# A change to a kernel

A Trainium2 kernel in raw Bass. Each change is traced through the code before it is run; then its result is given, and at the end why.

## The inputs

From the reference program:

~~~python
kernel_name = 'mk_adaln_d1_jaxref_r4_50fd78'
~~~

The reference program's inputs, by name, type and shape:

~~~text
L0_attn_x: float32 [8, 1024, 256]
L0_attn_W_q: float32 [256, 256]
L0_attn_W_k: float32 [256, 256]
L0_attn_W_v: float32 [256, 256]
L0_attn_W_o: float32 [256, 256]
L0_attn_W_down_kv: float32 [256, 64]
L0_attn_W_up_k: float32 [64, 256]
L0_attn_W_up_v: float32 [64, 256]
L0_ffn_w_gate: float32 [704, 256]
L0_ffn_w_up: float32 [704, 256]
L0_ffn_w_down: float32 [256, 704]
L0_c: float32 [8, 256]
L0_wmod: float32 [256, 1536]
~~~

## The kernel

This version passes the check below. Parts that the changes do not touch are left out, as marked.

~~~python
from contextlib import ExitStack
import concourse.bass as bass
from concourse import mybir
F32 = mybir.dt.float32
BF16 = mybir.dt.bfloat16
U32 = mybir.dt.uint32
ALU = mybir.AluOpType
ACT = mybir.ActivationFunctionType
AX = mybir.AxisListType
P = 128
B, S, D = 8, 1024, 256
H, HD, DL = 16, 16, 64
# ... lines 13 to 16 left out
TILES = S // P
HALF = 512
UH = 4
UNITS = H // UH
TERMS = 6
KROWS = TERMS * HD
# ... lines 23 to 26 left out
ROWS = KROWS + 3
TOEPLITZ = 2 * S - P
QUANT_STEPS = 10
# ... lines 30 to 37 left out
def setup_stage(nc, ctx, t, keep):
    st = ctx.enter_context(ExitStack())
    def sb(name, shape, dt):
        return st.enter_context(nc.sbuf_tensor(name, shape, dt))
    def sem(name):
        return st.enter_context(nc.semaphore(name))
# ... lines 44 to 50 left out
    mod_ps = st.enter_context(nc.psum_tensor("mod_ps", [P, HALF], F32))
    turn_ps = st.enter_context(nc.psum_tensor("turn_ps", [P, HALF], F32))
    down_ps = st.enter_context(nc.psum_tensor("down_ps", [P, HALF], F32))
# ... lines 54 to 57 left out
    block = st.enter_context(nc.Block())
    @block.sync
    def _(sp):
# ... lines 61 to 69 left out
        sp.dma_start(keep["ident"][:], t["ident"]).then_inc(weights_in, 16)
        sp.dma_start(wmod_lo[:], t["wmod"][:, 0:2 * D].rearrange("(k p) n -> p k n", p=P)).then_inc(weights_in, 16)
    @block.scalar
# ... lines 73 to 75 left out
    @block.tensor
    def _(pe):
# ... lines 78 to 85 left out
        for r in range(DC):
            for k in range(DC):
                mm = pe.transpose(turn_ps[:, (k * DC + r) * P:(k * DC + r + 1) * P],
                                  wkv[:, r, k * P:(k + 1) * P], keep["ident"][:])
# ... lines 90 to 96 left out
    @block.vector
    def _(dve):
# ... lines 99 to 110 left out
        nc.vector.tensor_scalar(keep["wq_s"][:], keep["wq"][:], float(D) ** -0.5, None, ALU.mult).then_inc(setup_done, 1)
        dve.wait_ge(setup_done, 4)
    st.close()
def project_stage(nc, ctx, t, keep):
    st = ctx.enter_context(ExitStack())
    TH = HALF // P
    BLOCKS = 8
    RING = 8
    def sb(name, shape, dt):
        return st.enter_context(nc.sbuf_tensor(name, shape, dt))
    def sem(name):
        return st.enter_context(nc.semaphore(name))
# ... lines 123 to 132 left out
    full = sb("full", [P, RING, HALF], F32)
    rest = sb("rest", [P, RING, HALF], F32)
    parts = sb("parts", [P, RING, 3, HALF], BF16)
    v_out = [sb(f"v_out{i}", [P, TH, H, VW], F32) for i in range(2)]
    xt_ps = st.enter_context(nc.psum_tensor("xt_ps", [P, DC, HALF], F32))
    q_ps = st.enter_context(nc.psum_tensor("q_ps", [P, DC, HALF], F32))
    lat_ps = st.enter_context(nc.psum_tensor("lat_ps", [P, HALF], F32))
    v_ps = st.enter_context(nc.psum_tensor("v_ps", [P, HALF], F32))
    k_ps = st.enter_context(nc.psum_tensor("k_ps", [P, DC, HALF], F32))
# ... lines 142 to 151 left out
    parts_free = [sem(f"parts_free{i}") for i in range(RING)]
    v_free = [sem(f"v_free{i}") for i in range(2)]
    block = st.enter_context(nc.Block())
# ... lines 155 to 157 left out
    @block.sync
    def _(sp):
# ... lines 160 to 165 left out
        def store(b, hf):
            for n in range(BLOCKS):
# ... lines 168 to 170 left out
                sp.dma_start(t["splits"][b, 2 * tensor + version, :, chunk * P:(chunk + 1) * P,
                                         hf * HALF:(hf + 1) * HALF].rearrange("t p c -> p t c"),
                             parts[:, n % RING]).then_inc(parts_free[n % RING], 16)
            sp.wait_ge(v_copied, 2 * (2 * b + hf) + 2)
            for u in range(UNITS):
                sp.dma_start(t["v"][b, u, :, hf * TH:(hf + 1) * TH, :],
                             v_out[hf][:, :, u * UH:(u + 1) * UH, :].rearrange("p t h c -> p t (h c)")
# ... lines 178 to 187 left out
        for i in range(RING):
            sp.wait_ge(parts_free[i], 16 * (1 + BLOCKS // RING * 2))
# ... lines 190 to 194 left out
        for i in range(RING):
            sp.wait_ge(parts_free[i], 16 * (1 + BLOCKS // RING * 2 * B))
        for i in range(2):
            sp.wait_ge(v_free[i], 16 * UNITS * (1 + B))
    @block.vector
    def _(dve):
        dve.sem_inc(x_free, 2)
        dve.sem_inc(q_free, 1)
        dve.sem_inc(k_free, 1)
# ... lines 204 to 216 left out
        def normalise(b, hf):
            h = 2 * b + hf
            dve.wait_ge(rstd_ready, h + 1)
            for i in range(TH):
                op = nc.vector.tensor_scalar(xhat[hf][:, i, :], x_in[hf][:, i, :], mean_var[:, i, 0:1],
                                             rstd[:, i:i + 1], ALU.subtract, ALU.mult)
                op.then_inc(xhat_ready, 1)
            dve.wait_ge(xhat_ready, TH * (h + 1))
            dve.sem_inc(x_free, 1)
        def splits(b, hf):
            h = 2 * b + hf
            def scaled(n):
# ... lines 229 to 231 left out
                op = nc.vector.tensor_tensor(full[:, n % RING, :], source[:, chunk, :],
                                             rows[:, version ^ tensor, hf * HALF:(hf + 1) * HALF], ALU.mult)
                op.then_inc(full_ready, 1)
                if n % 4 == 3:
                    dve.wait_ge(full_ready, BLOCKS * h + n + 1)
                    dve.sem_inc((q_free, k_free)[tensor], 1)
            def without_high(n):
                dve.wait_ge(high_ready, BLOCKS * h + n + 1)
                nc.vector.tensor_tensor(rest[:, n % RING, :], full[:, n % RING, :], parts[:, n % RING, 0, :],
# ... lines 241 to 259 left out
    @block.gpsimd
    def _(pool):
# ... lines 262 to 271 left out
        def low_parts(b, hf):
            for n in range(BLOCKS):
# ... lines 274 to 276 left out
                nc.gpsimd.tensor_tensor(parts[:, n % RING, 2, :], rest[:, n % RING, :], parts[:, n % RING, 1, :],
# ... lines 278 to 287 left out
    @block.tensor
    def _(pe):
        def turn(b, hf):
            h = 2 * b + hf
            pe.wait_ge(xhat_ready, TH * (h + 1))
            for i in range(TH):
                for k in range(DC):
                    mm = pe.transpose(xt_ps[:, k, i * P:(i + 1) * P], xhat[hf][:, i, k * P:(k + 1) * P],
                                      keep["ident"][:])
# ... lines 297 to 312 left out
        def project_kv(b, hf):
# ... lines 314 to 319 left out
            for i in range(TH):
                at = (v_ps, lat_ps)[i // 2][:, i % 2 * D:(i % 2 + 1) * D]
                mm = pe.matmul(at, lat_t[hf][:, i * P:(i + 1) * P], keep["wup_v"][:], start=True, stop=True)
                if i % 2 == 1:
                    mm.then_inc(v_ready, 1)
        def steps(b):
            for hf in range(2):
                project_q(b, hf)
                latent(b, hf)
                if later(b, hf, 1):
                    turn(*later(b, hf, 1))
                project_kv(b, hf)
        turn(0, 0)
# ... lines 333 to 335 left out
    @block.scalar
    def _(act):
        for i in range(RING):
            act.sem_inc(parts_free[i], 16)
        for i in range(2):
            act.sem_inc(v_free[i], 16 * UNITS)
        act.sem_inc(lat_free, 1)
        act.wait_ge(v_preset, 5)
        n_mod = DC * B
        def modulate(b, hf):
            h = 2 * b + hf
            count = held(act, h + 1)
            for k in range(DC):
                at = held(act, k * B + b)
# ... lines 350 to 352 left out
                nc.scalar.activation(h_t[hf][:, k, :], xt_ps[:, k, :], ACT.Identity,
                                     bias=keep["mod_cols"][:, bass.ds(at, 1)],
                                     scale=keep["mod_cols"][:, bass.ds(n_mod + at, 1)]).then_inc(h_ready, 1)
        def copy_latent(b, hf):
            h = 2 * b + hf
            act.wait_ge(lat_ready, h + 1)
            nc.scalar.activation(lat_t[hf][:], lat_ps[0:DL, :], ACT.Copy).then_inc(lat_copied, 1)
        def copy_v(b, hf):
            h = 2 * b + hf
            act.wait_ge(v_free[hf], 16 * UNITS * (b + 1))
            for i, bank in enumerate((v_ps, lat_ps)):
                act.wait_ge(v_ready, 2 * h + i + 1)
                nc.scalar.activation(
                    v_out[hf][:, 2 * i:2 * i + 2, :, 0:HD],
                    bank[:].rearrange("p (t h c) -> p t h c", t=2, h=H), ACT.Copy).then_inc(v_copied, 1)
            act.wait_ge(v_copied, 2 * (h + 1))
            act.sem_inc(lat_free, 1)
        def high(b, hf, n):
            h = 2 * b + hf
            act.wait_ge(full_ready, BLOCKS * h + n + 1)
            act.wait_ge(parts_free[n % RING], 16 * (BLOCKS // RING * h + n // RING + 1))
            nc.scalar.activation(parts[:, n % RING, 0, :], full[:, n % RING, :], ACT.Copy).then_inc(high_ready, 1)
        def middle(b, hf, n):
            act.wait_ge(rest_ready, BLOCKS * (2 * b + hf) + n + 1)
            nc.scalar.activation(parts[:, n % RING, 1, :], rest[:, n % RING, :], ACT.Copy).then_inc(middle_ready, 1)
# ... lines 378 to 392 left out
            steps(b)
        steps(B - 1)
    st.close()
def load_stack(sp, t, dst, terms, b, u, version, loaded):
    for n, part in enumerate(terms):
        sp.dma_start(dst[n * HD:(n + 1) * HD],
                     t["splits"][b, version, part, u * UH * HD:(u + 1) * UH * HD, :].rearrange(
                         "(h d) s -> d h s", d=HD)).then_inc(loaded, 16)
def attend_stage(nc, ctx, t, w):
    st = ctx.enter_context(ExitStack())
    STEPS = 16
    MAX_TILES = UH * TILES
    PER_STEP = MAX_TILES // STEPS
    AHEAD = MAX_TILES // 2
    DIAG = 4
    SCORE_TILES = STEPS * UH
# ... lines 409 to 414 stand in the diff
    def sb(name, shape, dt):
        return st.enter_context(nc.sbuf_tensor(name, shape, dt))
    def sem(name):
        return st.enter_context(nc.semaphore(name))
    low = [[first[0:ROWS]] + [sb(f"{n}_low{i}", [ROWS, UH, S], BF16) for i in range(1, UNITS)]
           for n, first in zip("qk", w["first_low"])]
    up = [[sb(f"{n}_up{i}", [ROWS, UH, S], BF16) for i in range(2)] for n in "qk"]
    v = [sb(f"v{i}", [P, TILES, UH, VW], F32) for i in range(2)]
    probs = sb("probs", [P, PROBS, UH, HALF], F32)
    diag = sb("diag", [P, 2, UH, P], F32)
    shift = sb("shift", [P, 2, UH, HALF], F32)
    toeplitz = w["toeplitz"]
    diag_decay = sb("diag_decay", [P, P], F32)
    unread = sb("unread", [P, 2, S], BF16)
    row_max = sb("row_max", [P, 2, UH * TILES], F32)
    max_rest = sb("max_rest", [P, UH * TILES], F32)
    max_parts = sb("max_parts", [P, 3, UH * TILES], BF16)
    max_turned = sb("max_turned", [3 * UH * TILES, P], BF16)
    max_whole = sb("max_whole", [UH * TILES, P], F32)
    ident_bf = sb("ident_bf", [P, P], BF16)
    out_t = sb("out_t", [P, OUTS, HALF], F32)
# ... lines 436 to 446 stand in the diff
    const_loaded, minus_ones_set, ident_ready = sem("const_loaded"), sem("minus_ones_set"), sem("ident_ready")
    low_loaded = [w["first_low_loaded"]] + [sem(f"low_loaded{i}") for i in range(1, UNITS)]
    up_loaded = [sem(f"up_loaded{i}") for i in range(2)]
    v_loaded = [sem(f"v_loaded{i}") for i in range(2)]
# ... lines 451 to 467 stand in the diff
        return 2 * DIAG * unit + sum(is_diagonal(j) for j in range(g))
    def steps_back(b, u, g, n):
        return (b, u, g - n) if g >= n else (b if u > 0 else b - 1, (u - 1) % UNITS, g - n + STEPS)
    def steps_on(b, u, g):
        return (b, u, g + 1) if g < STEPS - 1 else (b if u < UNITS - 1 else b + 1, (u + 1) % UNITS, 0)
    def tiles_of(b, u, g, last):
        later = 1 if g < STEPS // 2 else 2
        if last and later == 1 or isinstance(b, int) and UNITS * b + u + later >= UNITS * B:
# ... lines 476 to 481 stand in the diff
        def load_low(b, u):
            load_stack(sp, t, low[0][u], Q_TERMS, b, u, Q_LOW, low_loaded[u])
            load_stack(sp, t, low[1][u], K_TERMS, b, u, K_LOW, low_loaded[u])
        def load_up(b, u):
            load_stack(sp, t, up[0][u % 2], Q_TERMS, b, u, Q_UP, up_loaded[u % 2])
            load_stack(sp, t, up[1][u % 2], K_TERMS, b, u, K_UP, up_loaded[u % 2])
        def load_v(b, u):
            sp.dma_start(v[u % 2][:].rearrange("p k h c -> p k (h c)"), t["v"][b, u]).then_inc(v_loaded[u % 2], 16)
        def load_max_rows(unit, u):
            sp.wait_ge(max_turn_copied, 2 * (unit + 1))
            n = UH * TILES
            for q in (low[0][u], up[0][u % 2]):
                for i in range(3):
                    sp.dma_start(q[KROWS + i:KROWS + i + 1].rearrange("o h (c q) -> o (h c) q", q=P),
                                 max_turned[i * n:(i + 1) * n, :]).then_inc(max_rows_loaded, 16)
            if unit > 0:
                sp.wait_ge(shift_loaded[1], 16 * unit)
            sp.dma_start(t["max_whole"], max_whole[:]).then_inc(max_stored, 16)
        def load_shift(unit, hf):
            sp.wait_ge(max_stored, 16 * (unit + 1))
            if unit > 0:
                sp.wait_ge(diag_shifted, 2 * DIAG * (unit - 1) + DIAG * (hf + 1))
            sp.dma_start(shift[:, hf], t["max_whole"].rearrange("(h c) q -> h (c q)", c=TILES)[
                :, hf * HALF:(hf + 1) * HALF].unsqueeze(0).broadcast_to([P, UH, HALF])).then_inc(shift_loaded[hf], 16)
        def store_out(unit, hf):
            b, u, n = unit // UNITS, unit % UNITS, 2 * unit + hf
            queries = slice(hf * HALF, (hf + 1) * HALF)
            sp.wait_ge(out_copied, n + 1)
            for h in range(UH):
                sp.dma_start(t["attn_t"][b, u * UH + h, :, queries],
                             out_t[h * VW:h * VW + HD, n % OUTS, :]).then_inc(out_stored[n % OUTS], 16)
            sp.dma_start(t["sums"][b, u * UH:(u + 1) * UH, queries],
                         out_t[HD:P:VW, n % OUTS, :]).then_inc(out_stored[n % OUTS], 16)
# ... lines 515 to 522 stand in the diff
                if unit > 0:
                    sp.wait_ge(pv_done, STEPS * unit)
                load_v((unit + 1) // UNITS, (unit + 1) % UNITS)
            if unit > 0:
                store_out(unit - 1, 1)
            store_out(unit, 0)
            if nonlast:
                load_max_rows(unit + 1, (unit + 1) % UNITS)
                load_shift(unit + 1, 0)
            if unit + 3 < UNITS * B:
                load_low((unit + 3) // UNITS, (unit + 3) % UNITS)
        load_up(0, 0)
        load_v(0, 0)
        load_low(0, 1)
        load_low(0, 2)
        load_max_rows(0, 0)
        load_shift(0, 0)
        load_shift(0, 1)
        for at, source in enumerate((2, 5, 3, 4)):
            sp.dma_start(w["wmod_hi"][:, :, at, :], t["wmod"][:, source * D:(source + 1) * D].rearrange(
# ... lines 543 to 546 left out
                         (w["wgu"][0:LAST_I, full, :], t["w_gate"][full * P:FF, :]),
                         (w["wgu"][LAST_I:P, full, :], t["w_up"][0:P - LAST_I, :]),
                         (w["wgu"][:, full + 1:GC, :], t["w_up"][P - LAST_I:FF, :].rearrange("(k p) n -> p k n", p=P))):
            sp.dma_start(dst, src).then_inc(weights_loaded, 16)
        for unit in range(UNITS * B):
            step(unit)
        store_out(UNITS * B - 1, 1)
        for i in range(OUTS):
            sp.wait_ge(out_stored[i], 16 * OUT_STORES * 2 * UNITS * B // OUTS)
    @block.gpsimd
    def _(pool):
        for i in range(UNITS):
            nc.gpsimd.memset(low[1][i][KROWS:KROWS + 3], -1.0).then_inc(minus_ones_set, 1)
        for i in range(2):
            nc.gpsimd.memset(up[1][i][KROWS:KROWS + 3], -1.0).then_inc(minus_ones_set, 1)
        pool.wait_ge(const_loaded, 16)
# ... lines 563 to 576 stand in the diff
            nc.gpsimd.tensor_tensor(diag[:, g % 2], diag[:, g % 2], shift[:, hf, :, at:at + P],
                                    ALU.subtract).then_inc(diag_shifted, 1)
        def unit_steps(unit):
            for g in range(DIAG):
                if unit < LATE:
                    decay_diagonal(unit, g)
                shift_diagonal(unit, g)
            for g in range(TILES + DIAG, STEPS):
                if unit < LATE:
                    decay_diagonal(unit, g)
                shift_diagonal(unit, g)
        for unit in range(UNITS * B):
            unit_steps(unit)
# ... lines 590 to 595 stand in the diff
                if i == 0:
                    pe.wait_ge(low_loaded[u], 16 * 2 * TERMS * (b + 1))
                bank_was_free(pe, maxima_done, unit, MAX_TILES, i)
            h, qb = i // TILES, i % TILES
            mm = pe.matmul(max_ps[:, i % 2, half * HALF:(half + 1) * HALF], low[0][u][0:KROWS, h, qb * P:(qb + 1) * P],
                           low[1][u][0:KROWS, h, half * HALF:(half + 1) * HALF], start=True, stop=True)
            if half == 1:
# ... lines 603 to 641 stand in the diff
            if g == 0:
                pe.wait_ge(v_loaded[u % 2], 16 * (unit // 2 + 1))
            if kb == 0:
# ... lines 645 to 651 stand in the diff
            mm.then_inc(pv_done, 1)
        def unit_steps(b, u, first, last):
            unit = UNITS * b + u
            for g in range(STEPS):
                ahead = tiles_of(b, u, g, last)
                for h, halves in enumerate(((0,), (1, 2), (3,), ())):
                    scores(b, u, g, h)
                    if ahead:
                        for j in halves:
# ... lines 661 to 667 stand in the diff
        def max_tiles(u, n):
            for i in range(n):
                for half in range(2):
                    max_tile(0, u, i, half)
        max_tiles(0, MAX_TILES)
        pe.wait_ge(minus_ones_set, UNITS + 2)
        turn_maxima(0)
        max_tiles(1, AHEAD)
        diagonals(0, 0, 0)
        for u in range(UNITS):
            unit_steps(0, u, u == 0, False)
        for b in range(1, B - 1):
            for u in range(UNITS):
                unit_steps(b, u, False, False)
        for u in range(UNITS):
            unit_steps(B - 1, u, False, u == UNITS - 1)
        for g in range(STEPS - LAG, STEPS):
            values(B - 1, UNITS - 1, g)
    @block.scalar
    def _(act):
        def copy_out(unit, hf):
            n = 2 * unit + hf
            act.wait_ge(pv_done, TILES * (n + 1))
            if n >= OUTS:
# ... lines 692 to 712 stand in the diff
            unit = UNITS * b + u
            last = unit == UNITS * B - 1
            for g in range(STEPS):
                if not (first and g < PROBS):
# ... lines 717 to 730 stand in the diff
        for b in range(1, B):
            for u in range(UNITS):
                unit_steps(b, u, False)
        diagonal_exp(B - 1, UNITS - 1, STEPS - 1)
        copy_out(UNITS * B - 1, 1)
    @block.vector
    def _(dve):
        nc.vector.tensor_copy(ident_bf[:], w["ident"][:]).then_inc(ident_ready, 1)
        dve.wait_ge(const_loaded, 16)
        def maxima(b, u, i):
            at = S - P - i % TILES * P
            count = held(dve, MAX_TILES * (UNITS * b + u) + i + 1)
            dve.wait_ge(const_loaded, 16)
            dve.wait_ge(max_scores_ready, count)
            nc.vector.tensor_tensor_reduce(unread[:, i % 2, :], max_ps[:, i % 2, :], toeplitz[:, at:at + S],
                                           1.0, -3.0e38, ALU.mult, ALU.max,
                                           row_max[:, u % 2, i:i + 1]).then_inc(maxima_done, 1)
        def split_maxima(b, u, part):
            unit, whole = UNITS * b + u, row_max[:, u % 2]
            if part == 0:
                dve.wait_ge(maxima_done, MAX_TILES * (unit + 1))
                nc.vector.tensor_copy(max_parts[:, 0, :], whole).then_inc(max_parts_ready, 1)
            elif part == 1:
                dve.wait_ge(max_parts_ready, 3 * unit + 1)
                nc.vector.tensor_tensor(max_rest[:], whole, max_parts[:, 0, :],
                                        ALU.subtract).then_inc(max_rest_ready, 1)
                nc.vector.tensor_tensor(max_parts[:, 1, :], whole, max_parts[:, 0, :],
                                        ALU.subtract).then_inc(max_parts_ready, 1)
            else:
                dve.wait_ge(max_rest_ready, unit + 1)
# ... lines 761 to 779 stand in the diff
        FREE_STEPS = STEPS + STEPS // 2
        def round_weights(step):
            pieces = len(weights) * QUANT_STEPS
# ... lines 783 to 790 stand in the diff
                              weight_scale).then_inc(weight_step, 1)
        def unit_steps(b, u, last):
            unit = UNITS * b + u
            following = (b, u + 1) if u < UNITS - 1 else (b + 1, 0)
            for g in range(STEPS):
                ahead = tiles_of(b, u, g, last)
                for i in range(PER_STEP):
                    if ahead:
# ... lines 799 to 806 stand in the diff
                    round_weights(STEPS * (u - UNITS) + g + FREE_STEPS)
        for i in range(MAX_TILES):
# ... lines 809 to 815 stand in the diff
            unit_steps(0, u, False)
        for b in range(1, B - 1):
            for u in range(UNITS):
                unit_steps(b, u, False)
        for u in range(UNITS):
            unit_steps(B - 1, u, u == UNITS - 1)
        dve.wait_ge(weight_step, QUANT_STEPS * len(weights))
        dve.wait_ge(wmod_loaded, 16 * 4)
    st.close()
def in_blocks(v):
    return v.rearrange("p (n c) -> p n c", c=FP4_BLOCK)
def by_block(v):
    return v.unsqueeze(2).broadcast_to([P, v.shape[-1], FP4_BLOCK])
def quantise_step(nc, step, x, buf, scale_part):
    width = x.shape[-1]
    n = width // FP4_BLOCK
# ... lines 832 to 835 left out
    if step == 1:
        return nc.vector.tensor_scalar(scale, amax, 1.0 / 6.0, 1e-12, ALU.mult, ALU.max)
    if step == 2:
        return nc.vector.reciprocal(inverse, scale)
    if step == 3:
        return nc.vector.tensor_scalar(lowered, inverse, 1.0 - 2.0 ** -24, None, ALU.mult)
    if step == 4:
        return nc.vector.tensor_tensor(in_blocks(unit_x), in_blocks(x), by_block(lowered), ALU.mult)
    if step == 5:
        return nc.vector.tensor_scalar(magic.bitcast(U32), unit_x.bitcast(U32), 0x7F800000, None, ALU.bitwise_and)
    if step == 6:
        return nc.vector.tensor_scalar(magic, magic, 1.0, 1.5 * 2.0 ** 22, ALU.max, ALU.mult)
# ... lines 848 to 851 left out
    return nc.vector.tensor_tensor(in_blocks(x), in_blocks(unit_x), by_block(scale), ALU.mult)
def scale_step(nc, step, x, unit_x, scale_part, floor):
# ... lines 854 to 857 left out
    if step == 1:
        return nc.vector.scalar_tensor_tensor(scale, amax, 1.0 / 6.0, floor[:, 0:n], ALU.mult, ALU.max)
    if step == 2:
        return nc.vector.reciprocal(inverse, scale)
    return nc.vector.scalar_tensor_tensor(in_blocks(unit_x), in_blocks(x), 1.0 - 2.0 ** -24, by_block(inverse),
                                          ALU.mult, ALU.mult)
def feed_setup_stage(nc, ctx, t, w):
    st = ctx.enter_context(ExitStack())
    def sb(name, shape, dt):
        return st.enter_context(nc.sbuf_tensor(name, shape, dt))
    def sem(name):
        return st.enter_context(nc.semaphore(name))
# ... lines 870 to 879 left out
    row_ps = st.enter_context(nc.psum_tensor("row_ps", [P, 2, 2, HALF], F32))
    mod_ps = st.enter_context(nc.psum_tensor("wmod_ps", [P, 2, HALF], F32))
    turn_ps = st.enter_context(nc.psum_tensor("wturn_ps", [P, 2, HALF], F32))
# ... lines 883 to 887 left out
    block = st.enter_context(nc.Block())
    MOD_STEPS, SCALINGS = 6, 3
    GU_GROUPS = [(k, j) for k in range(DC) for j in range(0, GC, 4)]
    @block.sync
# ... lines 892 to 897 left out
    @block.gpsimd
    def _(pool):
        nc.gpsimd.tensor_copy(select[:], w["ident"][0:B, 0:B].unsqueeze(2).broadcast_to([B, B, P])
                              ).then_inc(select_ready, 1)
    @block.tensor
    def _(pe):
# ... lines 904 to 910 left out
        for i in range(IC):
# ... lines 912 to 914 left out
            for k in range(DC):
                mm = pe.transpose(turn_ps[0:r, n % 2, k * P:(k + 1) * P], wdn[:, k, i * P:i * P + r], w["ident"][:])
            mm.then_inc(w_turned, 1)
            n += 1
        for k, j0 in GU_GROUPS:
            pe.wait_ge(w_copied, n - 1)
            for j in range(j0, min(j0 + 4, GC)):
                mm = pe.transpose(turn_ps[:, n % 2, (j - j0) * P:(j - j0 + 1) * P], wgu[:, j, k * P:(k + 1) * P],
                                  w["ident"][:])
# ... lines 924 to 937 left out
    @block.scalar
    def _(act):
        def copy_rows(b):
            act.wait_ge(rows_ready, b + 1)
            nc.scalar.activation(w["rows"][:, b].rearrange("p a n -> p (a n)"), row_ps[:, b % 2, 1, :],
                                 ACT.Copy).then_inc(rows_copied, 1)
        n = 0
        for i in range(IC):
            r = P if i < IC - 1 else LAST_I
            act.wait_ge(w_turned, n + 1)
            nc.scalar.activation(wd_t[0:r, i, :], turn_ps[0:r, n % 2, 0:D], ACT.Copy).then_inc(w_copied, 1)
            n += 1
        for k, j0 in GU_GROUPS:
            j1 = min(j0 + 4, GC)
            act.wait_ge(w_turned, n + 1)
            nc.scalar.activation(w["wgu_t"][:, k, j0 * P:j1 * P], turn_ps[:, n % 2, 0:(j1 - j0) * P],
                                 ACT.Copy).then_inc(w_copied, 1)
# ... lines 955 to 957 left out
    @block.vector
    def _(dve):
        dve.wait_ge(mod_ready, 1)
        gates = mod_ps[0:B, 0, :].rearrange("p (a n) -> p a n", a=2)
        nc.vector.tensor_scalar(sign[:], gates, 0.0, 2.0, ALU.is_ge, ALU.mult).then_inc(mod_step, 1)
# ... lines 963 to 965 left out
        nc.vector.tensor_scalar(mod[:, 3, :], mod_ps[0:B, 1, D:2 * D], -1.0, -1.0, ALU.mult, ALU.add).then_inc(mod_step, 1)
        dve.wait_ge(mod_step, 4)
        nc.vector.tensor_tensor(size[:], gates, sign[:], ALU.mult).then_inc(mod_step, 1)
        dve.wait_ge(mod_step, 5)
        nc.vector.scalar_tensor_tensor(mod[:, 0:2, :], size[:], 0.25, sign[:], ALU.max, ALU.mult).then_inc(mod_step, 1)
# ... lines 971 to 975 left out
        for b in range(B):
            dve.wait_ge(rows_ready, b + 1)
            ga, gb = row_ps[:, b % 2, 0, 0:D], row_ps[:, b % 2, 0, D:2 * D]
            nc.vector.tensor_tensor(w["wo_g"][:, b], wo[:], ga.unsqueeze(1).broadcast_to([P, DC, D]),
                                    ALU.mult).then_inc(gated, 1)
            nc.vector.tensor_tensor(w["wd_g"][:, b, 0:full], wd_t[:, 0:full, :],
                                    gb.unsqueeze(1).broadcast_to([P, full, D]), ALU.mult).then_inc(gated, 1)
            nc.vector.tensor_tensor(w["wd_g"][0:LAST_I, b, full], wd_t[0:LAST_I, full, :], gb[0:LAST_I],
                                    ALU.mult).then_inc(gated, 1)
        dve.wait_ge(gated, SCALINGS * B)
    st.close()
def feed_stage(nc, ctx, t, w):
    st = ctx.enter_context(ExitStack())
# ... lines 989 to 999 left out
    def sb(name, shape, dt):
        return st.enter_context(nc.sbuf_tensor(name, shape, dt))
    def sem(name):
        return st.enter_context(nc.semaphore(name))
# ... lines 1004 to 1028 left out
    gu_ps = st.enter_context(nc.psum_tensor("gu_ps", [P, 3 * HALF], F32))
    turn_ps = st.enter_context(nc.psum_tensor("fturn_ps", [P, HALF], F32))
    out_ps = st.enter_context(nc.psum_tensor("fout_ps", [P, HALF], F32))
    down_ps = st.enter_context(nc.psum_tensor("fdown_ps", [P, HALF], F32))
    hid_ps = st.enter_context(nc.psum_tensor("hid_ps", [P, 2 * HALF], F32))
# ... lines 1034 to 1049 left out
    block = st.enter_context(nc.Block())
# ... lines 1051 to 1061 left out
    @block.sync
    def _(sp):
        def load(b, i):
# ... lines 1065 to 1072 left out
            for k in range(DC):
                sp.dma_start(inverse_in[i % 4][:, k, :], t["inverse"][b, k * heads:(k + 1) * heads, tokens].unsqueeze(
                    1).broadcast_to([heads, HD, P])).then_inc(tile_loaded[i % 4], 16)
# ... lines 1076 to 1081 left out
    @block.tensor
    def _(pe):
# ... lines 1084 to 1100 left out
        def turn_hidden(b, i):
            pe.wait_ge(hid_done, TILES * b + i + 1)
            pe.wait_ge(hid_copied, 2 * (TILES * b + i))
            for c in range(IC):
                rows = P if c < IC - 1 else LAST_I
                mm = pe.transpose(hid_ps[0:rows, c * P:(c + 1) * P], hid[i % 2][:, c * P:c * P + rows], w["ident"][:])
            mm.then_inc(hid_turned, 1)
        def turn_input(b, i):
# ... lines 1109 to 1111 left out
            for k in range(DC):
                mm = pe.transpose(turn_ps[:, k * P:(k + 1) * P], h2[i % 4][:, k * P:(k + 1) * P],
                                  w["ident"][:])
# ... lines 1115 to 1136 left out
    @block.scalar
    def _(act):
        for i in range(2):
            act.sem_inc(y_free[i], 16)
        def copy_turned(b, i):
            act.wait_ge(h2_turned, TILES * b + i + 1)
            nc.scalar.activation(turned[i % 2][:].rearrange("p k n -> p (k n)"), turn_ps[:, 0:DC * P],
                                 ACT.Copy).then_inc(turned_copied, 1)
# ... lines 1145 to 1151 left out
        def normalise(b, i):
# ... lines 1153 to 1157 left out
            nc.scalar.activation(normed[:], centred[:], ACT.Copy, scale=rstd[:]).then_inc(normed_ready, 1)
# ... lines 1159 to 1178 left out
        def copy_hidden(b, i):
# ... lines 1180 to 1182 left out
            nc.scalar.activation(hid_t[i % 2][:, 0:full, :].rearrange("p c n -> p (c n)"),
                                 hid_ps[:, 0:full * P], ACT.Copy).then_inc(hid_copied, 1)
            nc.scalar.activation(hid_t[i % 2][0:LAST_I, full, :], hid_ps[0:LAST_I, full * P:(full + 1) * P],
                                 ACT.Copy).then_inc(hid_copied, 1)
# ... lines 1187 to 1189 left out
        def iteration(b, i):
            if tile_at(b, i, MODULATE):
                normalise(*tile_at(b, i, MODULATE))
            if tile_at(b, i, TURN_INPUT):
                copy_turned(*tile_at(b, i, TURN_INPUT))
# ... lines 1195 to 1209 left out
    @block.gpsimd
    def _(pool):
# ... lines 1212 to 1217 left out
        def normalise_attention(b, i):
# ... lines 1219 to 1223 left out
            nc.gpsimd.tensor_tensor(attn[i % 2][:], attn_in[i % 4][:], inverse_in[i % 4][:],
                                    ALU.mult).then_inc(attn_ready, 1)
# ... lines 1226 to 1228 left out
        def modulate(b, i):
# ... lines 1230 to 1235 left out
            nc.gpsimd.tensor_tensor(scaled[:], normed[:], w["rows"][:, b, 1, :], ALU.mult).then_inc(scaled_ready, 1)
# ... lines 1237 to 1239 left out
        def input_product(b, i):
            n = TILES * b + i
            pool.wait_ge(h2_step, H2_STEPS * (n + 1))
            nc.gpsimd.tensor_tensor(in_blocks(h2[i % 4][:]), in_blocks(h2_buf[i % 2][0][:]),
                                    by_block(h2_scale[i % 2][:, 1, :]), ALU.mult).then_inc(h2_done, 1)
        def hidden_product(b, i):
# ... lines 1246 to 1250 left out
            nc.gpsimd.tensor_tensor(in_blocks(hid[i % 2][:]), in_blocks(unit_x[:]),
                                    by_block(hid_scale[i % 2][:, 1, :]), ALU.mult).then_inc(hid_done, 1)
# ... lines 1253 to 1264 left out
    @block.vector
    def _(dve):
        dve.sem_inc(down_free, 1)
# ... lines 1268 to 1304 left out
        def hidden(b, i):
# ... lines 1306 to 1309 left out
            nc.vector.tensor_tensor(hid[i % 2][:], gu_ps[:, FF:GU], silu[:], ALU.mult).then_inc(hid_ready, 1)
# ... lines 1311 to 1353 left out
def block_kernel(nc, x, wq, wk, wv, wo, w_down_kv, w_up_k, w_up_v, w_gate, w_up, w_down, c, wmod,
                 ident, decay_rows, toeplitz, diag_decay, out, stages="spaf"):
    t = {"x": x, "wq": wq, "wk": wk, "wv": wv, "wo": wo, "w_down_kv": w_down_kv, "w_up_k": w_up_k,
         "w_up_v": w_up_v, "w_gate": w_gate, "w_up": w_up, "w_down": w_down, "c": c, "wmod": wmod,
         "ident": ident, "decay_rows": decay_rows, "toeplitz": toeplitz,
         "diag_decay": diag_decay, "out": out}
    t["splits"] = nc.dram_tensor("splits", (B, 4, 3, D, S), BF16, kind="Internal").ap()
    t["v"] = nc.dram_tensor("v_padded", (B, UNITS, P, TILES, UH * VW), F32, kind="Internal").ap()
# ... lines 1362 to 1364 left out
    t["max_whole"] = nc.dram_tensor("max_whole_dram", (UH * TILES, P), F32, kind="Internal").ap()
    with ExitStack() as ctx:
        def sb(stack, name, shape, dt=F32):
            return stack.enter_context(nc.sbuf_tensor(name, shape, dt))
        w = {"ident": sb(ctx, "ident_sb", [P, P]), "silu_c": sb(ctx, "silu_c", [P, DC, B]),
             "wgu": sb(ctx, "wgu", [P, GC, D]), "wdn": sb(ctx, "wdn", [P, DC, FF]),
             "wmod_hi": sb(ctx, "wmod_hi", [P, DC, 4, D])}
        with ExitStack() as middle:
            w["first_low"] = [sb(middle, n + "_low0", [P, UH, S], BF16) for n in "qk"]
# ... lines 1374 to 1395 left out
def constants():
# ... lines 1397 to 1402 left out
    return {
        "ident": np.eye(P, dtype=np.float32),
        "decay_rows": np.ascontiguousarray(np.broadcast_to(rows.astype(np.float32), (P, 2, S))),
        "toeplitz": np.exp(-2.0 * decay * np.maximum(ahead, 0)).astype(np.float32),
        "diag_decay": np.exp(-2.0 * decay * np.maximum(behind, 0)).astype(np.float32),
# ... lines 1408 to 1423 left out
~~~

## The check

Each version is built for the chip and then run in the instruction-level simulator with its race detector on. The run must end, and the outputs must be finite and agree with the reference within bounds. A version can fail by a data race, a semaphore race, a deadlock, NaN or inf, wrong values, a read of memory that it has not written, or a refusal by the build. The simulator fills memory that was never written with NaN and refuses most reads of bytes that still belong to an earlier tile. The race detector takes semaphore waits and drains, with what follows from them, as order. Queue order serves between TensorE's matmuls and transposes, except in the row-tile case below; on another engine it does not order a compute instruction's write after an earlier compute instruction's read, whatever the distance. It also counts as data races, when nothing orders them, two engines on one PSUM bank and 32-partition quadrant, reads included; two matmuls from different row tiles of one tiling mode into one bank and quadrant; and two Pool instructions in which different Q7 cores both read or both write the same 16 partitions, the cores being counted from each operand's start partition. A wait on an engine's compute instruction covers its earlier compute instructions. Most reads of SBUF or PSUM bytes last written under another tensor's name are refused, padding included.

## Change 1, to the kernel above

~~~diff
--- before.py
+++ after.py
@@ -409,6 +409,7 @@
     LAG = 2
     PROBS = 4
     DIAG_EXP = 1
+    RING = 3
     LATE = UNITS * B - 2
     OUTS = 4
     OUT_STORES = UH + 1
@@ -436,11 +437,8 @@
     weight_buf = [first[:].rearrange("p h s -> p (h s)").bitcast(F32) for first in w["first_low"]]
     weight_scale = weight_buf[0][:, GU:GU + 4 * (GU // FP4_BLOCK)].rearrange("p (a n) -> p a n", a=4)
     max_ps = st.enter_context(nc.psum_tensor("max_ps", [P, 2, S], F32))
-    score_ps = st.enter_context(nc.psum_tensor("score_ps", [P, 2, HALF], F32))
-    side_ps = st.enter_context(nc.psum_tensor("side_ps", [P, UH, P], F32))
+    score_ps = st.enter_context(nc.psum_tensor("score_ps", [P, RING, HALF], F32))
     pv_ps = st.enter_context(nc.psum_tensor("pv_ps", [P, HALF], F32))
-    turned_max = side_ps[0:3 * UH * TILES, 0, 0:P // 2].bitcast(BF16)
-    turned_whole = side_ps[0:UH * TILES, 1, :]
     weights_loaded, weight_step = sem("weights_loaded"), sem("weight_step")
     wmod_loaded = sem("wmod_loaded")
     max_stored, shift_loaded = sem("max_stored"), [sem(f"shift_loaded{i}") for i in range(2)]
@@ -451,17 +449,31 @@
     max_rows_loaded = sem("max_rows_loaded")
     max_scores_ready, max_parts_ready, max_rest_ready = (
         sem("max_scores_ready"), sem("max_parts_ready"), sem("max_rest_ready"))
-    max_turn_ready, max_turn_copied = sem("max_turn_ready"), sem("max_turn_copied")
-    scores_ready, pv_done = sem("scores_ready"), sem("pv_done")
-    diag_ready, diag_copied, diag_decayed, diag_shifted, diag_exp_done = (
-        sem("diag_ready"), sem("diag_copied"), sem("diag_decayed"), sem("diag_shifted"), sem("diag_exp_done"))
+    max_turn_copied = sem("max_turn_copied")
+    ring_ready, ring_drained, pv_done = sem("ring_ready"), sem("ring_drained"), sem("pv_done")
+    diag_decayed, diag_shifted, diag_exp_done = sem("diag_decayed"), sem("diag_shifted"), sem("diag_exp_done")
     out_copied = sem("out_copied")
     out_stored = [sem(f"out_stored{i}") for i in range(OUTS)]
-    maxima_done, exp_done = sem("maxima_done"), sem("exp_done")
+    maxima_done = sem("maxima_done")
     block = st.enter_context(nc.Block())
+    def ring_order_table():
+        return {tile: i for i, tile in enumerate(ring_order())}
     def bank_was_free(eng, done, unit, per_unit, i):
         if not (isinstance(unit, int) and per_unit * unit + i < 2):
             eng.wait_ge(done, per_unit * unit + i - 1)
+    def ring_order():
+        yield "turn", 0
+        yield "diagonal", 0, 0
+        for unit in range(UNITS * B):
+            for g in range(STEPS):
+                for h in range(UH):
+                    yield "score", unit, g, h
+                    if h == 1 and g < STEPS - 1 and is_diagonal(g + 1):
+                        yield "diagonal", unit, g + 1
+                    if h == 1 and g == STEPS - 1 and unit < UNITS * B - 1:
+                        yield "diagonal", unit + 1, 0
+                if g == 9 and unit < UNITS * B - 1:
+                    yield "turn", unit + 1
     def is_diagonal(g):
         return g % TILES // DIAG == g // TILES
     def diagonals_before(unit, g):
@@ -476,6 +488,7 @@
             return None
         first = (g * PER_STEP + AHEAD) % MAX_TILES
         return (b, u + later, first) if u + later < UNITS else (b + 1, (u + later) % UNITS, first)
+    ring_at = ring_order_table()
     @block.sync
     def _(sp):
         sp.dma_start(diag_decay[:], t["diag_decay"]).then_inc(const_loaded, 16)
@@ -515,8 +528,7 @@
         def step(unit):
             nonlast = unit < UNITS * B - 1
             if unit > 0:
-                sp.wait_ge(exp_done, SCORE_TILES * unit)
-                sp.wait_ge(diag_copied, 2 * DIAG * unit)
+                sp.wait_ge(ring_drained, ring_at["score", unit, 0, 0])
                 load_shift(unit, 1)
             if nonlast:
                 load_up((unit + 1) // UNITS, (unit + 1) % UNITS)
@@ -563,14 +575,14 @@
         pool.wait_ge(minus_ones_set, UNITS + 2)
         def decay_diagonal(unit, g):
             n = diagonals_before(unit, g)
-            pool.wait_ge(diag_copied, n + 1)
+            pool.wait_ge(ring_drained, ring_at["diagonal", unit, g] + 1)
             if n > 0:
                 pool.wait_ge(diag_shifted, n)
             nc.gpsimd.tensor_tensor(diag[:, g % 2], diag[:, g % 2], diag_decay[:].unsqueeze(1).broadcast_to([P, UH, P]),
                                     ALU.mult).then_inc(diag_decayed, 1)
         def shift_diagonal(unit, g):
             n, hf, at = diagonals_before(unit, g), g // TILES, g % DIAG * P
-            pool.wait_ge(diag_copied if unit >= LATE else diag_decayed, n + 1)
+            pool.wait_ge(diag_decayed, n + 1)
             if n > 0:
                 pool.wait_ge(diag_shifted, n)
             pool.wait_ge(shift_loaded[hf], 16 * (unit + 1))
@@ -590,6 +602,11 @@
     @block.tensor
     def _(pe):
         pe.wait_ge(ident_ready, 1)
+        def ring_free(*tile):
+            at = ring_at[tile]
+            if at >= RING:
+                pe.wait_ge(ring_drained, at - RING + 1)
+            return at % RING
         def max_tile(b, u, i, half):
             unit = UNITS * b + u
             if half == 0:
@@ -603,39 +620,37 @@
                 mm.then_inc(max_scores_ready, 1)
         def turn_maxima(unit):
             pe.wait_ge(max_parts_ready, 3 * (unit + 1))
-            if unit > 0:
-                pe.wait_ge(diag_copied, 2 * DIAG * unit - DIAG)
-            pe.transpose(turned_max, max_parts[:].rearrange("p t n -> p (t n)"), ident_bf[:])
-            pe.transpose(turned_whole, row_max[:, unit % 2], w["ident"][:]).then_inc(max_turn_ready, 1)
+            bank = score_ps[:, ring_free("turn", unit), :]
+            pe.transpose(bank[0:3 * UH * TILES, 0:P // 2].bitcast(BF16),
+                         max_parts[:].rearrange("p t n -> p (t n)"), ident_bf[:])
+            pe.transpose(bank[0:UH * TILES, P:2 * P], row_max[:, unit % 2], w["ident"][:]).then_inc(ring_ready, 1)
         def scores(b, u, g, h):
             hf, kb = g // TILES, g % TILES
-            unit, i = UNITS * b + u, UH * g + h
+            unit = UNITS * b + u
             if g == 0 and h == 0:
                 pe.wait_ge(up_loaded[u % 2], 16 * 2 * TERMS * (2 * b + u // 2 + 1))
                 pe.wait_ge(max_rows_loaded, 16 * 6 * (unit + 1))
             q0, q1 = hf * HALF, (hf + 1) * HALF
             turn = max(q0, min(kb * P, q1))
             ks = slice(kb * P, (kb + 1) * P)
-            bank_was_free(pe, exp_done, unit, SCORE_TILES, i)
+            slot = ring_free("score", unit, g, h)
             if turn > q0:
-                mm = pe.matmul(score_ps[:, i % 2, 0:turn - q0], up[1][u % 2][:, h, ks],
+                mm = pe.matmul(score_ps[:, slot, 0:turn - q0], up[1][u % 2][:, h, ks],
                                up[0][u % 2][:, h, q0:turn], start=True, stop=True)
             if is_diagonal(g):
                 turn += P
             if q1 > turn:
-                mm = pe.matmul(score_ps[:, i % 2, turn - q0:HALF], low[1][u][:, h, ks],
+                mm = pe.matmul(score_ps[:, slot, turn - q0:HALF], low[1][u][:, h, ks],
                                low[0][u][:, h, turn:q1], start=True, stop=True)
-            mm.then_inc(scores_ready, 1)
+            mm.then_inc(ring_ready, 1)
         def diagonals(b, u, g):
             unit, kb = UNITS * b + u, g % TILES
             ks = slice(kb * P, (kb + 1) * P)
-            if g == 0 and unit == 0 or g == TILES + DIAG and unit < UNITS * B - 1:
-                pe.wait_ge(max_turn_copied, 2 * (unit + 1 + (g > 0)))
-            pe.wait_ge(diag_copied, diagonals_before(unit, g))
+            slot = ring_free("diagonal", unit, g)
             for h in range(UH):
-                mm = pe.matmul(side_ps[:, h, :], low[1][u][0:KROWS, h, ks], low[0][u][0:KROWS, h, ks],
+                mm = pe.matmul(score_ps[:, slot, h * P:(h + 1) * P], low[1][u][0:KROWS, h, ks], low[0][u][0:KROWS, h, ks],
                                start=True, stop=True)
-            mm.then_inc(diag_ready, 1)
+            mm.then_inc(ring_ready, 1)
         def values(b, u, g):
             hf, kb = g // TILES, g % TILES
             unit = UNITS * b + u
@@ -645,7 +660,7 @@
                 pe.wait_ge(out_copied, 2 * unit + hf)
             if is_diagonal(g):
                 pe.wait_ge(diag_exp_done, diagonals_before(unit, g + 1))
-            pe.wait_ge(exp_done, SCORE_TILES * unit + UH * (g + 1))
+            pe.wait_ge(ring_drained, ring_at["score", unit, g, UH - 1] + 1)
             for h in range(UH):
                 mm = pe.matmul(pv_ps[h * VW:(h + 1) * VW, :], v[u % 2][:, kb, h, :], probs[:, g % PROBS, h, :],
                                start=(kb == 0), stop=(kb == TILES - 1))
@@ -661,7 +676,8 @@
                             max_tile(ahead[0], ahead[1], ahead[2] + j // 2, j % 2)
                     if h == 1 and is_diagonal((g + 1) % STEPS) and not (last and g == STEPS - 1):
                         diagonals(*steps_on(b, u, g))
-                if not (first and g < LAG):
+                if g % 2 == 1 and not (first and g < LAG):
+                    values(*steps_back(b, u, g, LAG + 1))
                     values(*steps_back(b, u, g, LAG))
                 if g == 9 and not last:
                     turn_maxima(unit + 1)
@@ -692,21 +708,37 @@
                 act.wait_ge(out_stored[n % OUTS], 16 * OUT_STORES * (n // OUTS))
             nc.scalar.activation(out_t[:, n % OUTS, :], pv_ps[:], ACT.Copy).then_inc(out_copied, 1)
         def exp(unit, g, h):
-            i = UH * g + h
-            first = P if is_diagonal(g) and g % DIAG == 0 else 0
-            end = HALF - P if is_diagonal(g) and g % DIAG == DIAG - 1 else HALF
-            act.wait_ge(scores_ready, SCORE_TILES * unit + i + 1)
-            nc.scalar.activation(probs[:, g % PROBS, h, first:end], score_ps[:, i % 2, first:end],
-                                 ACT.Exp).then_inc(exp_done, 1)
+            at = ring_at["score", unit, g, h]
+            block = g % DIAG * P
+            pieces = [(0, block), (block + P, HALF)] if is_diagonal(g) else [(0, HALF)]
+            act.wait_ge(ring_ready, at + 1)
+            for first, end in pieces:
+                if first < end:
+                    op = nc.scalar.activation(probs[:, g % PROBS, h, first:end], score_ps[:, at % RING, first:end],
+                                              ACT.Exp)
+            op.then_inc(ring_drained, 1)
         def copy_diagonal(b, u, g):
-            n = diagonals_before(UNITS * b + u, g)
-            act.wait_ge(diag_ready, n + 1)
+            n, at = diagonals_before(UNITS * b + u, g), ring_at["diagonal", UNITS * b + u, g]
+            act.wait_ge(ring_ready, at + 1)
             if n >= 2:
                 act.wait_ge(diag_exp_done, n - 1)
-            nc.scalar.activation(diag[:, g % 2], side_ps[:], ACT.Copy).then_inc(diag_copied, 1)
+            nc.scalar.activation(diag[:, g % 2].rearrange("p h n -> p (h n)"), score_ps[:, at % RING, :],
+                                 ACT.Copy).then_inc(ring_drained, 1)
+        def copy_turned(unit):
+            at = ring_at["turn", unit]
+            bank = score_ps[:, at % RING, :]
+            act.wait_ge(ring_ready, at + 1)
+            if unit > 0:
+                act.wait_ge(max_rows_loaded, 16 * 6 * unit)
+                act.wait_ge(max_stored, 16 * unit)
+            nc.scalar.activation(max_turned[:], bank[0:3 * UH * TILES, 0:P // 2].bitcast(BF16),
+                                 ACT.Copy).then_inc(max_turn_copied, 1)
+            nc.scalar.activation(max_whole[:], bank[0:UH * TILES, P:2 * P], ACT.Copy).then_inc(max_turn_copied, 1)
+            act.wait_ge(max_turn_copied, 2 * (unit + 1))
+            act.sem_inc(ring_drained, 1)
         def diagonal_exp(b, u, g):
             unit, at = UNITS * b + u, g % DIAG * P
-            act.wait_ge(exp_done, SCORE_TILES * unit + UH * (g + 1))
+            act.wait_ge(ring_drained, ring_at["score", unit, g, UH - 1] + 1)
             act.wait_ge(diag_shifted, diagonals_before(unit, g + 1))
             nc.scalar.activation(probs[:, g % PROBS, :, at:at + P], diag[:, g % 2], ACT.Exp).then_inc(diag_exp_done, 1)
         def unit_steps(b, u, first):
@@ -717,14 +749,17 @@
                     act.wait_ge(pv_done, STEPS * unit + g - PROBS + 1)
                 for h in range(UH):
                     exp(unit, g, h)
+                    if h == 0 and g == 2 and not first:
+                        copy_out(unit - 1, 1)
+                    if h == 0 and g == TILES + 2:
+                        copy_out(unit, 0)
+                    if h == 1 and is_diagonal((g + 1) % STEPS) and not (last and g == STEPS - 1):
+                        copy_diagonal(*steps_on(b, u, g))
                     if h == DIAG_EXP and not (first and g == 0) and is_diagonal((g - 1) % STEPS):
                         diagonal_exp(*steps_back(b, u, g, 1))
-                if is_diagonal((g + 1) % STEPS) and unit + (g == STEPS - 1) < LATE:
-                    copy_diagonal(*steps_on(b, u, g))
-                if g == 1 and not first:
-                    copy_out(unit - 1, 1)
-                if g == TILES + 1:
-                    copy_out(unit, 0)
+                if g == 9 and not last:
+                    copy_turned(unit + 1)
+        copy_turned(0)
         copy_diagonal(0, 0, 0)
         for u in range(UNITS):
             unit_steps(0, u, u == 0)
@@ -761,19 +796,10 @@
                 dve.wait_ge(max_parts_ready, 3 * unit + 2)
                 nc.vector.tensor_tensor(max_parts[:, 2, :], max_rest[:], max_parts[:, 1, :],
                                         ALU.subtract).then_inc(max_parts_ready, 1)
-        def copy_turned(unit):
-            dve.wait_ge(max_turn_ready, unit + 1)
-            dve.wait_ge(max_rows_loaded, 16 * 6 * unit)
-            if unit > 0:
-                dve.wait_ge(max_stored, 16 * unit)
-            nc.vector.tensor_copy(max_turned[:], turned_max).then_inc(max_turn_copied, 1)
-            nc.vector.tensor_copy(max_whole[:], turned_whole).then_inc(max_turn_copied, 1)
         def decay_diagonal(b, u, g):
-            n = diagonals_before(UNITS * b + u, g)
-            dve.wait_ge(diag_ready, n + 1)
-            dve.wait_ge(diag_exp_done, n - 1)
-            nc.vector.tensor_tensor(diag[:, g % 2], side_ps[:], diag_decay[:].unsqueeze(1).broadcast_to([P, UH, P]),
-                                    ALU.mult).then_inc(diag_copied, 1)
+            dve.wait_ge(ring_drained, ring_at["diagonal", UNITS * b + u, g] + 1)
+            nc.vector.tensor_tensor(diag[:, g % 2], diag[:, g % 2], diag_decay[:].unsqueeze(1).broadcast_to([P, UH, P]),
+                                    ALU.mult).then_inc(diag_decayed, 1)
         gu = w["wgu"][:].rearrange("p k n -> p (k n)")
         weights = (w["wdn"][:].rearrange("p k n -> p (k n)"), gu[:, 0:GU], gu[:, GU:2 * GU])
         SPLIT_AT = ((7, 1), (8, 0), (8, 1))
@@ -783,8 +809,7 @@
             for n in range(pieces * step // FREE_STEPS, pieces * (step + 1) // FREE_STEPS):
                 if n == 0:
                     dve.wait_ge(weights_loaded, 16 * 5)
-                    dve.wait_ge(exp_done, SCORE_TILES * (UNITS * (B - 1) + 1))
-                    dve.wait_ge(diag_copied, 2 * DIAG * (UNITS * (B - 1) + 1))
+                    dve.wait_ge(ring_drained, ring_at["score", UNITS * (B - 1) + 1, 0, 0])
                 else:
                     dve.wait_ge(weight_step, n)
                 quantise_step(nc, n % QUANT_STEPS, weights[n // QUANT_STEPS], weight_buf,
@@ -799,8 +824,6 @@
                         maxima(ahead[0], ahead[1], ahead[2] + i)
                     if not last and (g, i) in SPLIT_AT:
                         split_maxima(*following, SPLIT_AT.index((g, i)))
-                    if not last and (g, i) == (10, 0):
-                        copy_turned(unit + 1)
                 if is_diagonal((g + 1) % STEPS) and LATE <= unit + (g == STEPS - 1) < UNITS * B:
                     decay_diagonal(*steps_on(b, u, g))
                 if not ahead:
@@ -809,7 +832,6 @@
             maxima(0, 0, i)
         for i in range(3):
             split_maxima(0, 0, i)
-        copy_turned(0)
         for i in range(AHEAD):
             maxima(0, 1, i)
         for u in range(UNITS):
~~~

### Trace

1. Hunks in diff order.
- `RING = 3` is added to attend_stage.
- `score_ps` grows from 2 to 3 banks, and `side_ps`, `turned_max` and `turned_whole` go.
- `scores_ready`, `exp_done`, `diag_ready`, `diag_copied` and `max_turn_ready` go. `ring_ready` and `ring_drained` replace them, with `ring_order` and `ring_at` numbering every use of the ring.
- SP `step` waits on `ring_drained` in place of two counts.
- Pool `decay_diagonal` waits on `ring_drained`, and `shift_diagonal` always waits on `diag_decayed`.
- PE: `ring_free` is added, turns, scores and diagonals go into ring slots, and `values` come in pairs on odd g.
- ACT: `exp` works in pieces, `copy_diagonal` reads the ring, `copy_turned` moves here from DVE, and the copies move inside the h loop.
- DVE: `copy_turned` goes, the late `decay_diagonal` works in place on `diag`, and `round_weights` waits on `ring_drained`.

2. PSUM space. `max_ps` [P, 2, 1024] F32 is 8 KiB, or 4 banks; `score_ps` is 3; `pv_ps` is 1. The total is 8 banks of 2 KiB, exactly what the Trainium skill's PSUM page gives per partition. It fits.

3. Does `ring_at` get built after its helpers? `ring_at = ring_order_table()` stands after `is_diagonal` and the other helpers are defined, so the names exist. `is_diagonal` holds for g = 0..3 and 12..15.

4. Does PE issue in ring order? PE issues `turn_maxima(0)`, `diagonals(0, 0, 0)`, then scores, with a diagonal after h == 1 and a turn after g == 9. The table yields turn 0 at 0, diagonal (0,0) at 1, score (0,0,0) at 2, score (0,0,1) at 3, diagonal (0,1) at 4, scores (0,0,2) and (0,0,3) at 5 and 6. At g = 15, h = 1 both give diagonal (unit+1, 0). The orders agree.

5. Does ACT drain in the same order? It runs `copy_turned(0)`, `copy_diagonal(0, 0, 0)`, exps with the diagonal copy after h == 1, and `copy_turned(unit + 1)` after g == 9. The count order matches. `act.sem_inc(ring_drained, 1)` is a sequencer step, but it follows `act.wait_ge(max_turn_copied, 2 * (unit + 1))`, which covers both copies and all earlier ACT instructions. That closes it.

6. Operands. The bf16 turn writes bank columns 0:64 as fp32 words, which is 128 bf16 elements, an even unit-step run from a bank start, so the paired 2-byte writes of a transpose land at their own addresses. The fp32 turn takes columns 128:256. At g = 0 the exp pieces are (0, 0), skipped, and (128, 512), exactly what the `low` matmul writes. At g = 3 the pieces are (0, 384) and an empty one, matching the `up` matmul. No unwritten column is read.

7. Does ACT's new place for `copy_diagonal` still meet its own wait? Its lines are `if n >= 2: act.wait_ge(diag_exp_done, n - 1)`, and `diag_exp_done` is raised by `nc.scalar.activation(probs[...], diag[:, g % 2], ACT.Exp).then_inc(diag_exp_done, 1)` in `diagonal_exp`, also on ACT. Running the first unit by hand:
- Before the steps: `copy_diagonal(0, 0, 0)`, n = 0, no wait.
- Step g = 0, h = 1: `copy_diagonal(0, 0, 1)`, n = 1, no wait. `diagonal_exp` is skipped by `not (first and g == 0)`.
- Step g = 1, h = 1: `is_diagonal(2)` holds, so `copy_diagonal(0, 0, 2)` comes first. `diagonals_before(0, 2)` is 0 + 2, so n = 2 and ACT waits for `diag_exp_done` >= 1.
- The next line, `if h == DIAG_EXP ...: diagonal_exp(*steps_back(b, u, g, 1))` with `DIAG_EXP = 1`, is what issues the exp of diagonal 0, the first increment. It stands after the wait on the same queue.

8. Could another increment meet that wait? The ACT body opens with `copy_turned(0)` and has no `sem_inc` of `diag_exp_done`. Pool, DVE and PE only wait on the semaphore or leave it alone. The old form put `copy_diagonal` after the whole h loop, so at g = 1 the exp of diagonal 0 was already issued; the move into the loop, ahead of the `DIAG_EXP` line, reverses this pair. The only lines of this stage left out load weights on SP, between visible `sp.dma_start` calls, and belong to no compute queue. The Trainium skill's PSUM page says the ScalarE queue is strict FIFO, so the exp cannot pass the blocked copy. ACT stops for ever at g = 1.

9. What stands still after it? ACT has drained positions 0..6 and, in step 1, scores h = 0 and h = 1 at positions 7 and 8, so `ring_drained` is 9. Diagonal (0, 2) at position 9 is never drained. PE's score (0,1,2) at 10 needs 8 and score (0,1,3) at 11 needs 9, so both issue; score (0,2,0) at 12 needs `ring_drained` >= 10 and blocks. SP then waits on `out_copied`, and DVE on `max_scores_ready`, which PE no longer raises. Nothing frees ACT.

10. Does anything fail before that point? Ring slot 0 is reused by position 3 only after `ring_drained` >= 1, and slot 1 by position 4 only after 2, so PE and ACT do not meet in a bank. Pool's in-place decay of diagonals 0 and 1 waits on `ring_drained` >= 2 and >= 5, after the ACT copies, and `diagonal_exp` would wait on `diag_shifted`. The turn's copies are ahead of SP's reads through `max_turn_copied`. The early stretch is clean.

11. Other places, briefly. Paired `values`: g = 3 issues 0 and 1, g = 15 issues 12 and 13, the next unit's g = 1 issues 14 and 15, and the tail covers the last two. ACT at g = 6 needs value 2, issued at PE step 5, so that schedule alone closes. `copy_out(unit - 1, 1)` at g = 2 needs value 15, issued at PE step 1, and also closes.

12. Late diagonals: `diag_decayed` is raised by Pool below unit 30 and by DVE from there. As DVE's decay of diagonal 240 waits only for ACT's copy, Pool's wait for 240 in `shift_diagonal(29, 15)` might be met by DVE's increment in place of Pool's decay of 239. That is a possible semaphore race, but it lies thirty units past the stop.

13. Weighing: the ACT self-wait at unit 0, g = 1 is certain on every schedule and comes first. The late shared count is only possible and never reached. The forecast is a hang, with ACT held at `diag_exp_done` >= 1.

Verdict before the run: it deadlocks (chance of passing: 2 in 100).

### Result

The version deadlocked.

~~~text
DeadlockException: Deadlock detected!
simulate(): machine quiescent with 43 timeline(s) still parked — deadlock:
  core 0 I-18744: parked on SemWait { wait: SyncWait { sync_type: semaphore, id: 174, ant_name: Some("diag_exp_done"), wait_mode: sem_ge_imm, wait_value: Some(1), wait_reg: None }, receive_overhead_ns: 8 }
  core 0 I-25949: parked on SemWait { wait: SyncWait { sync_type: semaphore, id: 165, ant_name: Some("max_scores_ready"), wait_mode: sem_ge_imm, wait_value: Some(53), wait_reg: None }, receive_overhead_ns: 7 }
  core 0 I-3219: parked on SemWait { wait: SyncWait { sync_type: semaphore, id: 175, ant_name: Some("out_copied"), wait_mode: sem_ge_imm, wait_value: Some(1), wait_reg: None }, receive_overhead_ns: 0 }
  core 0 I-4893: parked on SemWait { wait: SyncWait { sync_type: semaphore, id: 170, ant_name: Some("ring_drained"), wait_mode: sem_ge_imm, wait_value: Some(10), wait_reg: None }, receive_overhead_ns: 8 }
  core 0 I-6821: parked on SemWait { wait: SyncWait { sync_type: semaphore, id: 170, ant_name: Some("ring_drained"), wait_mode: sem_ge_imm, wait_value: Some(10), wait_reg: None }, receive_overhead_ns: 29 }
[cut]
~~~

## Trying a fix

Step 7 found it: I-18744's `diag_exp_done` >= 1 is the self-wait; step 9 gives the `ring_drained` >= 10 it strands. The repair tried here puts `diagonal_exp` before `copy_diagonal`. Step 12's shared `diag_decayed` also needs mending: DVE's decay must follow Pool's previous shift.

~~~diff
--- before.py
+++ after.py
@@ -754,8 +754,8 @@
                     if h == 0 and g == TILES + 2:
                         copy_out(unit, 0)
+                    if h == DIAG_EXP and not (first and g == 0) and is_diagonal((g - 1) % STEPS):
+                        diagonal_exp(*steps_back(b, u, g, 1))
                     if h == 1 and is_diagonal((g + 1) % STEPS) and not (last and g == STEPS - 1):
                         copy_diagonal(*steps_on(b, u, g))
-                    if h == DIAG_EXP and not (first and g == 0) and is_diagonal((g - 1) % STEPS):
-                        diagonal_exp(*steps_back(b, u, g, 1))
                 if g == 9 and not last:
                     copy_turned(unit + 1)
@@ -799,4 +799,5 @@
         def decay_diagonal(b, u, g):
             dve.wait_ge(ring_drained, ring_at["diagonal", UNITS * b + u, g] + 1)
+            dve.wait_ge(diag_shifted, diagonals_before(UNITS * b + u, g))
             nc.vector.tensor_tensor(diag[:, g % 2], diag[:, g % 2], diag_decay[:].unsqueeze(1).broadcast_to([P, UH, P]),
                                     ALU.mult).then_inc(diag_decayed, 1)
~~~

At g = 1 the exp of diagonal 0 now precedes the copy that needs it; at g = 15 and the next g = 0 the counts fit too. Ring order is unchanged, since `diagonal_exp` takes no ring position. DVE's first late decay waits for 240 shifts, so Pool's last counted wait is past. That wait rests on earlier ACT and SP work only, so no cycle is expected. A hidden race remains the main risk. Chance of passing: 82 in 100.

The patched version passed the check.

The pass confirms that the swap ends the hang and that all steps now run; it was not run on a chip. The DVE wait gives more order than needed: only the decay of 240 needs it, and the other fifteen late decays are held behind Pool's previous shift without need. Its hunk was not tested alone. "must follow" is too strong, since a separate semaphore would do. "earlier ACT and SP work only" is false: Pool raises `diag_shifted`, behind PE's diagonals.

## Why change 1 failed

A wait whose only increment stands later on the same in-order queue can never be met. The code gives the order of the two calls, and the Trainium skill's PSUM page gives the strict ScalarE FIFO. Before the change, `copy_diagonal` stood after the whole h loop, so the exp it needs had already been issued. A chip would hang too (not run).

The trace in hindsight. The forecast was right. Step 7 decided it by running n = 0, 1, 2 by hand, and step 8 showed that no other increment meets the wait. The counts in step 9 agree with the message.

Step 12's second fault, the shared `diag_decayed`, was never reached in the failing version, and no run showed it. By the code it is real: nothing there orders DVE's increment for 240 after Pool's wait for 240 or after Pool's decay of 239. In the patched version DVE first waits for the shift of 239, which stands after that wait. Step 8 takes the left-out SP lines to hold no increment of `diag_exp_done`; the wait that stayed parked in the run bears that out.

To carry over. When a change moves a semaphore wait, or an increment that it needs, on an in-order engine, run the first trip where the wait takes effect and the trips at the loop's ends. Check that the increments it needs neither stand behind it on the same engine nor depend on work that does.
